# A change to a kernel

A Trainium2 kernel in raw Bass. Each change is traced through the code before it is run; then its result is given, and at the end why.

## The inputs

From the reference program:

~~~python
kernel_name = 'mk_conv_attn_hybrid_d4_conv_nhwc1024_r4_fd8e2f'
~~~

The reference program's inputs, by name, type and shape:

~~~text
x: float32 [8, 16, 16, 256]
L0_conv_w_qkv0: float32 [256, 768]
L0_conv_w_out0: float32 [256, 256]
L0_conv_w_qkv1: float32 [256, 768]
L0_conv_w_out1: float32 [256, 256]
L1_conv_qkv_w: float32 [256, 768]
L1_conv_qkv_b: float32 [768]
L1_conv_proj_w: float32 [256, 256]
L1_conv_proj_b: float32 [256]
L1_conv_rel_pos_h: float32 [111, 16]
L1_conv_rel_pos_w: float32 [55, 16]
L2_attn_wq: float32 [256, 256]
L2_attn_bq: float32 [256]
L2_attn_wk: float32 [256, 256]
L2_attn_bk: float32 [256]
L2_attn_wv: float32 [256, 256]
L2_attn_bv: float32 [256]
L2_attn_wo: float32 [256, 256]
L2_attn_bo: float32 [256]
L2_attn_gamma: float32 [256]
L2_attn_beta: float32 [256]
L2_ffn_Wg: float32 [8, 256]
L2_ffn_gate_bank: float32 [8, 256, 256]
L2_ffn_up_bank: float32 [8, 256, 256]
L2_ffn_down_bank: float32 [8, 256, 256]
L3_attn_w_attn: float32 [256, 768]
L3_attn_b_attn: float32 [768]
L3_attn_w_proj: float32 [256, 256]
L3_attn_b_proj: float32 [256]
L3_ffn_Wg: float32 [8, 256]
L3_ffn_routing_bias: float32 [8]
L3_ffn_W1: float32 [8, 682, 256]
L3_ffn_W2: float32 [8, 682, 256]
L3_ffn_W3: float32 [8, 256, 682]
L3_ffn_Ws1: float32 [682, 256]
L3_ffn_Ws2: float32 [682, 256]
L3_ffn_Ws3: float32 [256, 682]
~~~

## The kernel

This version passes the check below. Parts that the changes do not touch are left out, as marked.

~~~python
from contextlib import ExitStack
import concourse.bass as bass
import numpy as np
from concourse import mybir
F32, R32, BF16 = mybir.dt.float32, mybir.dt.float32r, mybir.dt.bfloat16
ALU = mybir.AluOpType
ACT = mybir.ActivationFunctionType
AX = mybir.AxisListType
P = 128
IMAGES, SIDE, D = 8, 16, 256
SEQ = SIDE * SIDE
TOKENS = IMAGES * SEQ
TILES = TOKENS // P
KD = D // P
HEADS, DH = 16, 16
BLOCK = 512
BLOCKS = TOKENS // BLOCK
GROUP = 8
PAIRS = [(0, 0), (1, 0), (2, 0), (0, 1), (1, 1), (0, 2)]
STACK = len(PAIRS) * DH
SHIFT = 2
class Phase:
    def __init__(self, nc, name):
        self.nc, self.name, self.ctx, self.sems = nc, name, ExitStack(), []
    def sem(self, name):
        s = self.ctx.enter_context(self.nc.semaphore(f"{self.name}_{name}"))
        self.sems.append(s)
        return s
    def sbuf(self, name, shape, dt=F32):
        return self.ctx.enter_context(self.nc.sbuf_tensor(f"{self.name}_{name}", shape, dt))
    def __enter__(self):
        return self
    def __exit__(self, *e):
        if e[0] is None:
# ... lines 35 to 40 left out
class Chain:
    def __init__(self, eng, sem):
        self.eng, self.sem, self.n = eng, sem, 0
    def __call__(self, ins):
        self.n += 1
        ins.then_inc(self.sem, 1)
        self.eng.wait_ge(self.sem, self.n)
def split_matmuls(eng, out, lhs, rhs, n_k):
    terms = [(k, a, b) for k in range(n_k) for a, b in ((0, 0), (0, 1), (1, 0))]
    for i, (k, a, b) in enumerate(terms):
# ... lines 51 to 58 left out
def normalise(nc, G, name, norm, eps=1e-5):
    X, U, RT, ident, ps = G["X"], G["U"], G["RT"], G["ident"], G["psum"]
    gn = norm == "group"
    with Phase(nc, name) as ph:
# ... lines 63 to 70 left out
        transposed, evacuated, stats = ph.sem("transposed"), ph.sem("evacuated"), ph.sem("stats")
        group_in, group_out, var_ready, std_ready = (ph.sem("group_in"), ph.sem("group_out"),
                                                     ph.sem("var_ready"), ph.sem("std_ready"))
        chain, normed = ph.sem("chain"), ph.sem("normed")
# ... lines 75 to 78 left out
        with nc.Block() as block:
# ... lines 80 to 108 left out
            def _(dve):
# ... lines 110 to 121 left out
                if gn:
# ... lines 123 to 128 left out
                    link(dve.tensor_tensor(VE[:], ME[:, 1, :], TM[:], ALU.subtract))
# ... lines 130 to 134 left out
                for t in range(TILES):
                    if gn:
                        b, k = t // KD, t % KD
                        dst = RT[:, k, b * SEQ:(b + 1) * SEQ]
                        dve.tensor_scalar(dst, dst, mean(t), RS[:, t:t + 1], ALU.subtract, ALU.mult)\
                           .then_inc(normed, 1)
                    else:
                        dve.tensor_scalar(U[:, t, :], X[:, t, :], mean(t), RS[:, t:t + 1],
                                          ALU.subtract, ALU.mult).then_inc(normed, 1)
def project(nc, G, name, wqkv, bias, by_columns, vt, scr_q, scr_k, scr_v=None):
    RT, QF, KF, ps = G["RT"], G["QF"], G["KF"], G["psum"]
    with Phase(nc, name) as ph:
        WR = ph.sbuf("w_raw", [P, KD, 3 * D])
        WS = ph.sbuf("w_split", [P, 2, KD, 3 * D], R32)
        XS = ph.sbuf("x_split", [P, 2, 2, KD, BLOCK], R32)
        PT = ph.sbuf("parts", [P, 4, 3, BLOCK], BF16)
        R1 = ph.sbuf("rest", [P, 4, BLOCK])
        BQK = ph.sbuf("bias_qk", [P, 4])
        BV = ph.sbuf("bias_v", [P, 2, D])
        loaded, w_hi, w_lo = ph.sem("loaded"), ph.sem("w_hi"), ph.sem("w_lo")
        x_hi, x_lo = ph.sem("x_hi"), ph.sem("x_lo")
        qk_done, f_ready, part1, rest1, part2, part3 = (
            ph.sem(s) for s in ("qk_done", "f_ready", "part1", "rest1", "part2", "part3"))
        v_done, v_ready = ph.sem("v_done"), ph.sem("v_ready")
        spilled = [ph.sem(f"spilled{u}") for u in range(4)]
        v_spilled = ph.sem("v_spilled")
# ... lines 161 to 169 left out
        with nc.Block() as block:
            @block.sync
            def _(sp):
                col = 0
                for w in wqkv:
                    n = w.shape[1]
                    sp.dma_start(WR[:, :, col:col + n], w.rearrange("(k p) n -> p k n", p=P)).then_inc(loaded, 16)
                    col += n
                if bias:
# ... lines 179 to 182 left out
                    for i in range(2):
                        sp.dma_start(BV[:, i, :], bv.partition_broadcast(P)).then_inc(loaded, 16)
                for n in range(BLOCKS):
                    for u in range(4):
                        sp.wait_ge(part3, 4 * n + u + 1)
                        dst = (scr_q, scr_k)[u // 2][:, (u % 2) * P:(u % 2 + 1) * P, n * BLOCK:(n + 1) * BLOCK]
                        sp.dma_start(dst.rearrange("a p n -> p a n"), PT[:, u, :, :]).then_inc(spilled[u], 16)
                if scr_v is not None:
# ... lines 191 to 193 left out
                for u in range(4):
                    sp.wait_ge(spilled[u], 16 * BLOCKS)
            @block.tensor
            def _(pe):
                pe.wait_ge(w_hi, 1)
                pe.wait_ge(w_lo, 1)
                for n in range(BLOCKS):
# ... lines 201 to 203 left out
                    for u in range(4):
                        if n:
                            pe.wait_ge(f_ready, 4 * (n - 1) + u + 1)
                        split_matmuls(pe, ps[:, u, :], lambda a, k: WS[:, a, k, u * P:(u + 1) * P],
                                      lambda a, k: XS[:, s, a, k, :], KD).then_inc(qk_done, 1)
                    for h in range(2):
                        if n:
                            pe.wait_ge(v_ready, 2 * (n - 1) + h + 1)
                        for j in range(2):
                            t0 = (2 * h + j) * P
                            last = split_matmuls(pe, ps[:, 4 + h, j * D:(j + 1) * D],
                                                 lambda a, k: XS[:, s, a, k, t0:t0 + P],
                                                 lambda a, k: WS[:, a, k, 2 * D:3 * D], KD)
# ... lines 217 to 235 left out
            def _(dve):
# ... lines 237 to 245 left out
                dve.tensor_copy(WS[:, 0], WR[:]).then_inc(w_hi, 1)
                dve.wait_ge(w_hi, 1)
                dve.tensor_tensor(WS[:, 1], WR[:], WS[:, 0], ALU.subtract).then_inc(w_lo, 1)
                for n in range(BLOCKS):
                    for u in range(4):
                        dve.wait_ge(f_ready, 4 * n + u + 1)
                        if n:
                            dve.wait_ge(spilled[u], 16 * n)
                        dve.tensor_copy(PT[:, u, 0, :], feat(u, n)).then_inc(part1, 1)
                    if n + 2 < BLOCKS:
                        split_block(n + 2)
                    for u in range(4):
                        dve.wait_ge(rest1, 4 * n + u + 1)
                        dve.tensor_copy(PT[:, u, 1, :], R1[:, u, :]).then_inc(part2, 1)
                        dve.wait_ge(part2, 4 * n + u + 1)
                        dve.tensor_tensor(PT[:, u, 2, :], R1[:, u, :], PT[:, u, 1, :], ALU.subtract).then_inc(part3, 1)
# ... lines 262 to 267 left out
            def _(pool):
                def split_block(n):
                    pool.wait_ge(x_hi, n + 1)
                    for src, split in blocks(n):
                        last = pool.tensor_tensor(split(1), src, split(0), ALU.subtract)
# ... lines 273 to 275 left out
                for n in range(BLOCKS):
                    for u in range(4):
                        pool.wait_ge(part1, 4 * n + u + 1)
                        if n:
                            pool.wait_ge(part3, 4 * (n - 1) + u + 1)
                        pool.tensor_tensor(R1[:, u, :], feat(u, n), PT[:, u, 0, :], ALU.subtract).then_inc(rest1, 1)
                    if n + 2 < BLOCKS:
                        split_block(n + 2)
def attend(nc, G, name, kind, vt, scr_q, scr_k, wo, bo=None, scr_v=None, scr_r=None, by_columns=False):
    X, U, ident, ps, masks = G["X"], G["U"], G["ident"], G["psum"], G["mask"]
    softmax, rel, rows = kind != "linear", kind == "rel", kind == "rows"
    K = STACK + SHIFT if softmax else STACK
    RING = 3
    PR = 8
    UNITS = 16
    PER_BANK = 1 if softmax else 2
    ST_BANKS = 2 if softmax else 4
    TURNS = UNITS // PER_BANK
    with Phase(nc, name) as ph:
        QS = ph.sbuf("q_stack", [P, RING, HEADS, SEQ], BF16)
        KS = ph.sbuf("k_stack", [P, RING, HEADS, SEQ], BF16)
        RL = ph.sbuf("rel_stack", [P, RING, HEADS, SEQ], BF16) if rel else None
        VS = ph.sbuf("v_image", [P, 2, UNITS, 32])
        QK = ph.sbuf("staged", [STACK, 2, HEADS, SEQ], BF16) if rows else None
        VG = ph.sbuf("v_rows", [P, 2, 2, UNITS, DH]) if rows else None
        PB = ph.sbuf("probs", [P, PR, 2, SEQ])
        CR = ph.sbuf("context_raw", [P, 4, SEQ])
        CN = ph.sbuf("context", [P, 2, D])
        CT = ph.sbuf("context_t", [P, 2, KD, SEQ], R32)
        IV = ph.sbuf("inv_sum", [P, 2, HEADS])
        MX = ph.sbuf("maxima", [P, 2, 2, 8])
        MR = ph.sbuf("max_rows", [8, 2, 2, SEQ], BF16)
        WR = ph.sbuf("wo_raw", [P, KD, D])
        WS = ph.sbuf("wo_split", [P, 2, KD, D], R32)
        BO = ph.sbuf("bo", [P, D])
        names = ["w_loaded", "w_hi", "w_lo", "stacked", "v_loaded", "v_copied", "s_done", "s_used", "max_turned",
                 "neg_hi", "max_ready", "max_placed", "st_done", "probs", "pv_done", "cr_ready", "c_turned",
                 "inv_ready", "cn_ready", "cn_turned", "ct_hi", "ct_lo", "out_done", "x_ready", "setup", "biased", "permuted", "sp_steps"]
        S = {n: ph.sem(n) for n in names}
        n_stack = 2 * len(PAIRS) + (6 if rel else 0)
        per_half = 16 * 2
        def st_bank(u):
            if softmax:
                return ps[:, 2 + u % 2, :].rearrange("p (t q) -> p t q", t=2)
            return ps[:, u // 2 % 4, :].rearrange("p (u t q) -> p u t q", u=2, t=2)
        def s_bank(u):
            return ps[:, u % 2, :].rearrange("p (t k) -> p t k", t=2)
        def cols(stack, r, b, u, tile, width):
            return stack[0:r, b % RING, u, tile * P:tile * P + width]
        def index(b, n, k=0):
            return b * n + k
# ... lines 327 to 335 stand in the diff
                def load_v(b):
                    if not (isinstance(b, int) and b == 0):
                        hold(S["v_loaded"], b * 256)
                    for h in range(HEADS):
                        src = scr_v[bass.ds(b * SEQ, SEQ), h * DH:(h + 1) * DH].rearrange("(g s) d -> s g d", s=DH)
                        sp.dma_start(VG[(h % 8) * DH:(h % 8 + 1) * DH, b % 2, h // 8, :, :], src).then_inc(S["v_loaded"], 16)
                def stack(b):
                    if not (isinstance(b, int) and b == 0):
                        hold(S["stacked"], index(b, 16 * n_stack))
                        if rows:
                            hold(S["permuted"], b * 2)
                    for i, (a, c) in enumerate(PAIRS):
                        for j, (scr, part) in enumerate(((scr_q, a), (scr_k, c))):
                            src = scr[part, :, bass.ds(b * SEQ, SEQ)].rearrange("(h c) t -> c h t", c=DH)
                            r = slice(i * DH, (i + 1) * DH)
                            dst = QK[r, j, :, :] if rows else (QS, KS)[j][r, b % RING, :, :]
                            sp.dma_start(dst, src).then_inc(S["stacked"], 16)
                    if rel:
                        for i in range(6):
                            src = scr_r[i, :, bass.ds(b * SEQ, SEQ)].rearrange("(h c) t -> c h t", c=DH)
                            sp.dma_start(RL[i * DH:(i + 1) * DH, b % RING, :, :], src).then_inc(S["stacked"], 16)
                def place_max(b, half):
                    hold(S["max_ready"], index(b, 2, half + 1))
                    if not (isinstance(b, int) and b == 0 and half == 0):
                        hold(S["max_placed"], index(b, 2 * per_half, half * per_half))
                    for part in range(2):
                        row = QS[STACK + part:STACK + part + 1, b % RING, half * 8:half * 8 + 8, :]
                        sp.dma_start(row, MR[:, half, part, :]).then_inc(S["max_placed"], 16)
                def step(i, stacks=True, values=True, ahead=True):
                    if softmax:
                        place_max(i, 1)
                    if rows and values:
                        hold(S["v_copied"], index(i, 4, 4))
                        load_v(i + 2)
                    if softmax and ahead:
                        place_max(i + 1, 0)
                    if stacks:
                        if not rows:
# ... lines 374 to 379 stand in the diff
                if softmax:
                    place_max(0, 0)
                if rows:
                    load_v(1)
                stack(2)
                with sp.Fori(0, IMAGES - 3) as i:
                    step(i)
                step(IMAGES - 3, stacks=False)
                step(IMAGES - 2, stacks=False, values=False)
                step(IMAGES - 1, stacks=False, values=False, ahead=False)
            @block.tensor
            def _(pe):
                def stack_there(b):
                    if rows:
                        pe.wait_ge(S["permuted"], index(b, 2, 2))
                    else:
                        pe.wait_ge(S["stacked"], index(b, 16 * n_stack, 16 * n_stack))
                def scores_for_max(b, u):
                    pe.wait_ge(S["s_used"], index(b, UNITS, u + 1))
                    for t in range(2):
                        last = pe.matmul(s_bank(u)[:, t, :], cols(QS, STACK, b, u, t, P),
                                         cols(KS, STACK, b, u, 0, SEQ), start=True, stop=not rel)
                        if rel:
                            last = pe.matmul(s_bank(u)[:, t, :], cols(RL, STACK, b, u, t, P),
                                             G["where"][0:STACK, :], start=False, stop=True)
                    last.then_inc(S["s_done"], 1)
                def turn_max(b, half):
                    pe.wait_ge(S["s_used"], index(b, UNITS, 8 * half + 8 + 2))
# ... lines 408 to 412 left out
                def scores(b, u):
                    if u % PER_BANK == 0:
                        pe.wait_ge(S["probs"], index(b, TURNS, u // PER_BANK + 1))
                    if softmax and u % 8 == 0:
                        pe.wait_ge(S["max_placed"], index(b, 2 * per_half, (u // 8 + 1) * per_half))
                    for t in range(2):
                        if softmax:
                            last = pe.matmul(st_bank(u)[:, t, :], cols(KS, K, b, u, t, P), cols(QS, K, b, u, 0, SEQ),
                                             start=True, stop=not rel)
                            if rel:
                                last = pe.matmul(st_bank(u)[:, t, :], G["where"][0:STACK, t * P:(t + 1) * P],
                                                 cols(RL, STACK, b, u, 0, SEQ), start=False, stop=True)
                        else:
                            last = pe.matmul(st_bank(u)[:, u % 2, t, :], cols(KS, K, b, u, t, P), cols(QS, K, b, u, t, P),
# ... lines 427 to 429 left out
                def values(b, quad, k):
                    if not rows and k % 2 == 0:
                        return
                    if k < 2 and (k == 0 or not rows):
                        if quad % 2 == 0:
                            pe.wait_ge(S["cr_ready"], index(b, 2, quad // 2 + 1))
                        pe.wait_ge(S["v_copied"], index(b, 4, quad + 1))
                    n = k + 1 if rows else 4
                    pe.wait_ge(S["probs"], index(b, TURNS, (4 * quad + n) // PER_BANK + ST_BANKS))
                    bank = ps[:, 4, :]
                    for t in range(2) if rows else (k // 2,):
                        for j in range(4):
                            u = 4 * quad + (k if rows else j)
                            col = slice(32 * j, 32 * j + 32)
                            if rows:
                                pv = PB[:, u % PR, t, :].rearrange("p (a j s) -> p j a s", j=4, s=DH)[:, j]
                                out = bank[col, (u % 8) * 64:(u % 8) * 64 + 64]
                                last = pe.matmul(out, VS[:, t, u, :], pv, start=t == 0, stop=t == 1)
                            elif softmax:
                                out = bank[col, (quad % 2) * SEQ:(quad % 2 + 1) * SEQ]
                                last = pe.matmul(out, VS[:, t, u, :], PB[:, u % PR, t, :], start=t == 0, stop=t == 1)
                            else:
                                out = bank[col, (quad % 2) * SEQ + t * P:(quad % 2) * SEQ + (t + 1) * P]
                                last = pe.matmul(out, VS[:, t, u, :], PB[:, u % PR, t, 0:P], start=True, stop=True)
# ... lines 454 to 471 left out
                def project_out(b):
                    pe.wait_ge(S["ct_hi"], b + 1)
                    pe.wait_ge(S["ct_lo"], b + 1 + 1)
                    for t in range(2):
                        last = split_matmuls(pe, ps[:, 6, t * D:(t + 1) * D],
                                             lambda a, k: CT[:, a, k, t * P:(t + 1) * P],
                                             lambda a, k: WS[:, a, k, :], KD)
                    last.then_inc(S["out_done"], 1)
                def step(i, first=False, ahead=True):
                    for u in range(UNITS):
                        if softmax and ahead:
                            if u == 0:
                                stack_there(i + 1)
                            scores_for_max(i + 1, u)
                        elif u == 0:
                            stack_there(i)
                        scores(i, u)
                        if u >= 4:
                            values(i, u // 4 - 1, u % 4)
                        elif not first:
                            values(i - 1, 3, u)
                        if softmax and u == 1:
                            turn_max(i, 1)
                        if softmax and ahead and u == 9:
                            turn_max(i + 1, 0)
                        if not first and u in (6, 7):
                            turn_context(i - 1, u - 6)
                        if not first and u == 10:
# ... lines 500 to 515 stand in the diff
                step(last, ahead=False)
                for k in range(4):
                    values(last, 3, k)
                turn_context(last, 0)
                turn_context(last, 1)
                turn_normed(last)
                project_out(last)
            @block.scalar
            def _(act):
                act.sem_inc(S["cr_ready"], 1)
                def copy_context(b, half):
                    act.wait_ge(S["pv_done"], index(b, 4, 2 * half + 2))
                    if half == 0:
                        act.wait_ge(S["c_turned"], index(b, 2, 1))
                    bank = ps[:, 4, :]
                    if rows:
                        src = bank.rearrange("p (g a s) -> p a g s", a=4, s=DH)
                        dst = CR[:, :, half * P:(half + 1) * P].rearrange("p a (g s) -> p a g s", s=DH)
                        act.activation(dst, src, ACT.Copy).then_inc(S["cr_ready"], 1)
                    elif by_columns:
                        for a in range(2):
                            src = bank[:, a * SEQ:(a + 1) * SEQ].rearrange("p (x y) -> p x y", y=SIDE)
                            dst = CR[:, 2 * half + a, :].rearrange("p (y x) -> p x y", x=SIDE)
                            last = act.activation(dst, src, ACT.Copy)
# ... lines 540 to 547 left out
                def step(i, first=False):
                    for u in range(UNITS):
                        if not first and u == 4:
                            copy_context(i - 1, 1)
                        if u == 12:
                            copy_context(i, 0)
                        if not first and u == 13:
                            split_context(i - 1)
                        if softmax:
                            act.wait_ge(S["st_done"], index(i, UNITS, u + 1))
                            if not (first and u < PR) and u % 4 == 0:
                                act.wait_ge(S["pv_done"], index(i, 4, u // 4 - 1))
                            act.activation(PB[:, u % PR], st_bank(u), ACT.Exp, scale=0.25).then_inc(S["probs"], 1)
                if softmax:
                    act.sem_inc(S["probs"], ST_BANKS)
                step(0, first=True)
                with act.Fori(1, IMAGES) as i:
                    step(i)
                copy_context(IMAGES - 1, 1)
                split_context(IMAGES - 1)
            @block.vector
            def _(dve):
                dve.sem_inc(S["s_used"], 2)
                dve.sem_inc(S["ct_lo"], 1)
                dve.sem_inc(S["x_ready"], 1)
                dve.sem_inc(S["c_turned"], 1)
# ... lines 574 to 588 stand in the diff
                    dve.tensor_copy(words[0].rearrange("p g (h s) -> p g h s", s=DH // 2),
                                    words[1].rearrange("p h (g s) -> p g h s", s=DH // 2)).then_inc(S["permuted"], 1)
                def maxima(b, u):
                    dve.wait_ge(S["s_done"], index(b, UNITS, u + 1))
                    dve.tensor_reduce(MX[:, u // 8, :, u % 8], s_bank(u), AX.X, ALU.max).then_inc(S["s_used"], 1)
                def split_max(b, half, first=False):
                    dve.wait_ge(S["max_turned"], index(b, 2, half + 1))
                    if not first:
                        dve.wait_ge(S["max_placed"], index(b, 2 * per_half, (half - 1) * per_half))
                    bank = ps[0:8, 7, half * SEQ:(half + 1) * SEQ]
                    dve.tensor_scalar(MR[:, half, 0, :], bank, -1.0, None, ALU.mult).then_inc(S["neg_hi"], 1)
                    dve.wait_ge(S["neg_hi"], index(b, 2, half + 1))
                    dve.scalar_tensor_tensor(MR[:, half, 1, :], bank, -1.0, MR[:, half, 0, :], ALU.mult,
                                             ALU.subtract).then_inc(S["max_ready"], 1)
                def mask(b, u):
                    dve.wait_ge(S["st_done"], index(b, TURNS, u // 2 + 1))
                    dve.tensor_tensor(PB[:, u % PR:u % PR + 2, :, 0:P], st_bank(u),
                                      masks[:].unsqueeze(1).to_broadcast([P, 2, 2, P]), ALU.mult).then_inc(S["probs"], 1)
                def normalise_context(b, t):
                    dve.wait_ge(S["c_turned"], index(b, 2, t + 2))
                    src = ps[:, 5 + t, :].rearrange("p (h e) -> p h e", e=32)
                    dst = CN[:, t, :].rearrange("p (h e) -> p h e", e=DH)
                    if softmax:
                        dve.reciprocal(IV[:, t, :], src[:, :, DH]).then_inc(S["inv_ready"], 1)
                        dve.wait_ge(S["inv_ready"], index(b, 2, t + 1))
                        dve.tensor_tensor(dst, src[:, :, 0:DH], IV[:, t, :].unsqueeze(2).to_broadcast([P, HEADS, DH]),
                                          ALU.mult).then_inc(S["cn_ready"], 1)
                    else:
                        dve.tensor_copy(dst, src[:, :, 0:DH]).then_inc(S["cn_ready"], 1)
                def split_context(b):
                    dve.wait_ge(S["ct_hi"], b + 1)
                    dve.tensor_tensor(CT[:, 1], ps[:, 5, :].rearrange("p (k t) -> p k t", k=KD), CT[:, 0],
                                      ALU.subtract).then_inc(S["ct_lo"], 1)
                def add_out(b):
                    dve.wait_ge(S["out_done"], b + 2)
                    dst = (U if rows else X)[:, bass.ds(2 * b, 2), :]
                    dve.tensor_tensor(dst, ps[:, 6, :].rearrange("p (t n) -> p t n", t=2), dst,
                                      ALU.add).then_inc(S["x_ready"], 1)
                def step(i, first=False, ahead=True, more=True):
                    for u in range(UNITS):
                        if softmax and ahead:
                            maxima(i + 1, u)
                            if u == 10:
                                split_max(i + 1, 0)
                        if softmax and u == 2:
                            split_max(i, 1, first=first)
                        if not softmax:
                            if not (first and u < PR) and u % 4 == 0:
                                dve.wait_ge(S["pv_done"], index(i, 4, u // 4 - 1))
                            if u % 2 == 0:
                                mask(i, u)
                        if rows and more and u in (11, 13):
                            permute(i + 2, u // 13)
                        if not first and u == 8:
                            normalise_context(i - 1, 0)
                            normalise_context(i - 1, 1)
                        if not first and u == 12:
# ... lines 646 to 653 stand in the diff
                if softmax:
                    for u in range(UNITS):
                        maxima(0, u)
                        if u == 10:
                            split_max(0, 0, first=True)
# ... lines 659 to 665 stand in the diff
                step(IMAGES - 1, ahead=False, more=False)
                last = IMAGES - 1
                normalise_context(last, 0)
                normalise_context(last, 1)
                split_context(last)
                add_out(last)
            @block.gpsimd
            def _(pool):
                def copy_v(b, quad):
                    dst = VS[:, :, 4 * quad:4 * quad + 4, 0:DH]
                    if rows:
                        if quad == 0:
                            pool.wait_ge(S["v_loaded"], index(b, 256, 256))
                        for t in range(2):
                            last = pool.tensor_copy(dst[:, t], VG[:, b % 2, t, 4 * quad:4 * quad + 4])
                    else:
# ... lines 682 to 696 stand in the diff
                        copy_v(b, quad)
def relative(nc, G, name, rel_h, rel_w, scr_r):
    QF, ps = G["QF"], G["psum"]
# ... lines 700 to 710 stand in the diff
        def into(u, axis, g):
            x = F[:, u % 2, :].rearrange("p (b y x) -> p b y x", y=SIDE, x=SIDE)
            if axis == 0:
                return x[:, :, 4 * g:4 * g + 4, :].rearrange("p b q o -> p q b o")
            return x[:, :, :, 4 * g:4 * g + 4].rearrange("p b o q -> p q b o")
# ... lines 716 to 735 stand in the diff
                            pe.wait_ge(ready, 4 * (u - 2) + g + 1)
                        for q in range(4 * g, 4 * g + 4):
                            out = ps[:, bank, (q % 4) * P:(q % 4 + 1) * P]
                            last = pe.matmul(out, T[:, axis, q, :], queries(t, axis, q), start=True, stop=True)
                        last.then_inc(done, 1)
            @block.scalar
# ... lines 742 to 748 stand in the diff
                        for q in range(4):
                            last = act.activation(into(u, axis, g)[:, q], src[:, q], ACT.Copy, scale=4.0)
# ... lines 751 to 773 stand in the diff
    with Phase(nc, name) as ph:
        WG = ph.sbuf("wg", [P, KD, n_exp])
        BG = ph.sbuf("bias", [P, n_exp])
        LT = ph.sbuf("logits_t", [n_exp, TOKENS])
        L = ph.sbuf("logits", [P, TILES, n_exp])
        CMP = ph.sbuf("compared", [P, TILES, n_exp, n_exp])
        EQ = ph.sbuf("equal", [P, TILES, n_exp, n_exp])
        RK = ph.sbuf("rank", [P, TILES, n_exp])
        MK = ph.sbuf("mask", [P, TILES, n_exp])
        MX = ph.sbuf("max", [P, TILES])
        EX = ph.sbuf("exp", [P, TILES, n_exp])
        loaded, done, ready, turned, chain, shifted, exped = (
            ph.sem(s) for s in ("loaded", "done", "ready", "turned", "chain", "shifted", "exped"))
        w_loaded, w_hi, w_lo, x_hi, x_lo = (ph.sem(s) for s in ("w_loaded", "w_hi", "w_lo", "x_hi", "x_lo"))
        full = [P, TILES, n_exp, n_exp]
        with nc.Block() as block:
            @block.sync
            def _(sp):
                sp.dma_start(WR[:], w0).then_inc(w_loaded, 16)
                sp.dma_start(WG[:], wg).then_inc(loaded, 16)
                if bias is not None:
                    sp.dma_start(BG[:], bias.partition_broadcast(P)).then_inc(loaded, 16)
            @block.tensor
            def _(pe):
                pe.wait_ge(loaded, 16 * (1 + (bias is not None)))
                for n in range(BLOCKS):
# ... lines 800 to 802 left out
                    last.then_inc(done, 1)
                pe.wait_ge(ready, BLOCKS)
# ... lines 805 to 809 left out
            def _(act):
                act.wait_ge(w_loaded, 16)
                act.activation(WS[:, 0, 0], WR[:], ACT.Copy).then_inc(w_hi, 1)
                for n in range(BLOCKS):
                    act.wait_ge(done, n + 1)
                    act.activation(LT[:, n * BLOCK:(n + 1) * BLOCK], ps[0:n_exp, n, :], ACT.Copy).then_inc(ready, 1)
                if softmax:
# ... lines 817 to 819 left out
            def _(dve):
# ... lines 821 to 823 left out
                dve.tensor_tensor(XS[:, 1], RT[:], XS[:, 0], ALU.subtract).then_inc(x_lo, 1)
                dve.wait_ge(turned, 1)
                link(dve.tensor_copy(L[:], ps[:, 4, 0:TILES * n_exp].rearrange("p (t e) -> p t e", e=n_exp)))
                if bias is not None:
# ... lines 828 to 840 left out
                dst = GW[:, :, first_col:first_col + n_exp]
                if not softmax:
                    link(dve.tensor_copy(dst, MK[:]))
                    return
                link(dve.tensor_reduce(MX[:], L[:], AX.X, ALU.max))
                dve.tensor_tensor(EX[:], L[:], MX[:].unsqueeze(2).to_broadcast([P, TILES, n_exp]),
                                  ALU.subtract).then_inc(shifted, 1)
# ... lines 848 to 851 left out
                link(dve.tensor_tensor(dst, EX[:], MX[:].unsqueeze(2).to_broadcast([P, TILES, n_exp]), ALU.mult))
            @block.gpsimd
            def _(pool):
                pool.wait_ge(w_hi, 1)
                pool.tensor_tensor(WS[:, 0, 1], WR[:], WS[:, 0, 0], ALU.subtract).then_inc(w_lo, 1)
def experts(nc, G, name, w, n_exp, n_h):
    X, GW, ps = G["X"], G["GW"], G["psum"]
    WR, WS, XS = G["w_raw"], G["w_split"], G["x_split"]
# ... lines 860 to 865 left out
    with Phase(nc, name) as ph:
# ... lines 867 to 869 left out
        names = ["loaded", "w_hi", "w_split", "up_done", "silu", "hidden", "g_hi", "g_lo",
                 "used", "added", "sp_steps", "pe_steps"]
        S = {n: ph.sem(n) for n in names}
        TT = BLOCK // P
        def up(r, a, k, m, which):
            o = which * W1 + k * n_h * P + m * P
            return WS[:, r, a, o:o + P]
        def down(r, a, m):
            o = 2 * W1 + m * D
            return WS[:, r, a, o:o + D]
# ... lines 880 to 887 left out
        with nc.Block() as block:
            @block.sync
            def _(sp):
                sp.dma_start(WR[:], w[1]).then_inc(S["loaded"], 16)
                with sp.Fori(2, n_exp) as e:
                    sp.wait_ge(S["w_split"], PARTS * e - PARTS)
                    sp.sem_inc(S["sp_steps"], 1)
                    sp.dma_start(WR[:], w[bass.ds(e, 1)].rearrange("o p n -> (o p) n")).then_inc(S["loaded"], 16)
            @block.tensor
            def _(pe):
# ... lines 898 to 904 left out
                def use_hidden(e, r, n, m):
                    pe.wait_ge(S["g_lo"], (e * BLOCKS + n) * n_h + m + 1)
                    for t in range(TT):
                        if m == 0:
                            pe.wait_ge(S["added"], (e * BLOCKS + n) * TT + t + 1)
                        for i, (a, b) in enumerate(((0, 0), (0, 1), (1, 0))):
# ... lines 911 to 931 left out
            def _(act):
                def steps(e, r, n, splits):
                    for m in range(n_h):
# ... lines 935 to 937 left out
                        if m == LAG - 1 and splits:
# ... lines 939 to 942 left out
                            act.activation(WS[:, 1 - r, 0, q], WR[:, q], ACT.Copy).then_inc(S["w_hi"], 1)
# ... lines 944 to 949 left out
            def _(dve):
# ... lines 951 to 958 left out
                def steps(e, n, before):
                    first = before is None
# ... lines 961 to 980 left out
            def _(pool):
                def steps(e, r, n, splits):
                    for m in range(n_h):
                        pool.wait_ge(S["g_hi"], (e * BLOCKS + n) * n_h + m + 1)
                        pool.tensor_tensor(GS[:, 1, m % RG], GF[:, m % 2], GS[:, 0, m % RG],
                                           ALU.subtract).then_inc(S["g_lo"], 1)
                        if m == LAG - 1 and splits:
                            pool.wait_ge(S["w_hi"], e * PARTS + n + 1)
                            q = bass.ds(n * PART, PART)
                            pool.tensor_tensor(WS[:, 1 - r, 1, q], WR[:, q], WS[:, 1 - r, 0, q],
                                               ALU.subtract).then_inc(S["w_split"], 1)
# ... lines 992 to 996 left out
def program(nc, A, out, stop=None):
    scr = {n: nc.dram_tensor(f"scr_{n}", [3, D, TOKENS], BF16, kind="Internal").ap() for n in ("q0", "k0", "q1", "k1")}
    scr["r"] = nc.dram_tensor("scr_r", [6, D, TOKENS], BF16, kind="Internal").ap()
    scr["v"] = nc.dram_tensor("scr_v", [TOKENS, D], F32, kind="Internal").ap()
    with ExitStack() as ctx:
        def sb(name, shape, dt=F32):
            return ctx.enter_context(nc.sbuf_tensor(name, shape, dt))
        G = {"X": sb("x_tokens", [P, TILES, D]), "U": sb("u_tokens", [P, TILES, D]), "ident": sb("ident", [P, P]),
             "group_avg": sb("group_avg", [P, P]), "mask": sb("mask", [P, 2, P]),
             "where": sb("where", [STACK, SEQ], BF16), "before": sb("before", [P, 8, 8])}
        G["psum"] = ctx.enter_context(nc.psum_tensor("psum", [P, 8, 512], F32))
        X = G["X"]
        with Phase(nc, "load") as ph:
            where32 = ph.sbuf("where32", [STACK, SEQ])
            loaded, cast = ph.sem("loaded"), ph.sem("cast")
# ... lines 1012 to 1028 left out
        def attention_inputs():
            part = ExitStack()
            for n in ("RT", "QF", "KF"):
                G[n] = part.enter_context(nc.sbuf_tensor(f"{n}_{nc.next_id()}", [P, KD, TOKENS], F32))
# ... lines 1033 to 1047 left out
        attend(nc, G, "a2", "rel", G["v0"], scr["q0"], scr["k0"], A["L1_conv_proj_w"], A["L1_conv_proj_b"], scr_r=scr["r"])
# ... lines 1049 to 1054 left out
        attend(nc, G, "a3", "rows", G["v0"], scr["q0"], scr["k0"], A["L2_attn_wo"], A["L2_attn_bo"], scr_v=scr["v"])
# ... lines 1056 to 1059 left out
        def feed_forward(n, wg, bias, n_exp, top, first_col, softmax, w, n_h):
            with ExitStack() as part:
                G["GW"] = part.enter_context(nc.sbuf_tensor(f"gates{n}", [P, TILES, first_col + n_exp], F32))
                G["RT"] = part.enter_context(nc.sbuf_tensor(f"x_norm{n}", [P, KD, TOKENS], F32))
                G["x_split"] = part.enter_context(nc.sbuf_tensor(f"x_split{n}", [P, 2, KD, TOKENS], R32))
                G["w_raw"] = part.enter_context(nc.sbuf_tensor(f"w_raw{n}", [P, w.shape[2]], F32))
                G["w_split"] = part.enter_context(nc.sbuf_tensor(f"w_split{n}", [P, 2, 2, w.shape[2]], R32))
                normalise(nc, G, f"n{n}", "layer")
                route(nc, G, f"g{n}", wg, bias, n_exp, top, first_col, softmax, w[0])
# ... lines 1069 to 1083 left out
def store(nc, G, out):
    with Phase(nc, "store") as ph:
        stored = ph.sem("stored")
# ... lines 1087 to 1091 left out
def affine_norm(nc, G, name, gamma, beta, eps=1e-5):
    X, U = G["X"], G["U"]
    with Phase(nc, name) as ph:
# ... lines 1095 to 1098 left out
        loaded, chain, var_ready, std_ready, normed, scaled = (
            ph.sem(s) for s in ("loaded", "chain", "var_ready", "std_ready", "normed", "scaled"))
        with nc.Block() as block:
            @block.sync
            def _(sp):
                for i, v in enumerate((gamma, beta)):
                    sp.dma_start(GB[:, i, :], v.partition_broadcast(P)).then_inc(loaded, 16)
# ... lines 1106 to 1110 left out
            def _(dve):
# ... lines 1112 to 1120 left out
                for t in range(TILES):
                    link(dve.tensor_scalar(U[:, t, :], U[:, t, :], MV[:, t, 0:1], RS[:, t:t + 1], ALU.subtract, ALU.mult))
# ... lines 1123 to 1132 left out
def layouts(inputs):
# ... lines 1134 to 1136 left out
    out["rel_h"] = a["L1_conv_rel_pos_h"].T[:, dist]
    out["rel_w"] = a["L1_conv_rel_pos_w"].T[:, dist]
# ... lines 1139 to 1141 left out
    same = (i[:, None] // SIDE == i[None, :] // SIDE).astype(np.float32) / SIDE
    out["c_mask"] = np.stack([same, same], axis=1)
# ... lines 1144 to 1148 left out
    for n in ("L2_ffn_Wg", "L3_ffn_Wg"):
        out[n] = a[n].T.reshape(KD, P, -1).transpose(1, 0, 2)
# ... lines 1151 to 1155 left out
def expert_layout(w1, w2, w3):
# ... lines 1157 to 1161 left out
    return np.concatenate(ups + [down], axis=2)
# ... lines 1163 to 1172 left out
~~~

## The check

Each version is built for the chip and then run in the instruction-level simulator with its race detector on. The run must end, and the outputs must be finite and agree with the reference within bounds. A version can fail by a data race, a semaphore race, a deadlock, NaN or inf, wrong values, a read of memory that it has not written, or a refusal by the build. The simulator fills memory that was never written with NaN and refuses most reads of bytes that still belong to an earlier tile. The race detector takes semaphore waits and drains, with what follows from them, as order. Queue order serves between TensorE's matmuls and transposes, except in the row-tile case below; on another engine it does not order a compute instruction's write after an earlier compute instruction's read, whatever the distance. It also counts as data races, when nothing orders them, two engines on one PSUM bank and 32-partition quadrant, reads included; two matmuls from different row tiles of one tiling mode into one bank and quadrant; and two Pool instructions in which different Q7 cores both read or both write the same 16 partitions, the cores being counted from each operand's start partition. A wait on an engine's compute instruction covers its earlier compute instructions. Most reads of SBUF or PSUM bytes last written under another tensor's name are refused, padding included.

## Change 1, to the kernel above

~~~diff
--- before.py
+++ after.py
@@ -327,9 +327,6 @@
         with nc.Block() as block:
             @block.sync
             def _(sp):
-                sp.dma_start(WR[:], wo.rearrange("(k p) n -> p k n", p=P)).then_inc(S["w_loaded"], 16)
-                if bo is not None:
-                    sp.dma_start(BO[:], bo.partition_broadcast(P)).then_inc(S["w_loaded"], 16)
                 def hold(sem, value):
                     sp.wait_ge(sem, value)
                     sp.sem_inc(S["sp_steps"], 1)
@@ -374,6 +371,9 @@
                             hold(S["st_done"], index(i, TURNS, TURNS))
                         stack(i + 3)
                 stack(0)
+                sp.dma_start(WR[:], wo.rearrange("(k p) n -> p k n", p=P)).then_inc(S["w_loaded"], 16)
+                if bo is not None:
+                    sp.dma_start(BO[:], bo.partition_broadcast(P)).then_inc(S["w_loaded"], 16)
                 if rows:
                     load_v(0)
                 stack(1)
@@ -500,16 +500,15 @@
                             turn_normed(i - 1)
                         if not first and u == 14:
                             project_out(i - 1)
-                pe.wait_ge(S["setup"], 5)
-                pe.wait_ge(S["w_hi"], 1)
-                pe.wait_ge(S["w_lo"], 1)
                 stack_there(0)
                 if softmax:
                     for u in range(UNITS):
                         scores_for_max(0, u)
                         if u == 9:
                             turn_max(0, 0)
+                pe.wait_ge(S["setup"], RING + 2 if softmax else 2)
                 step(0, first=True)
+                pe.wait_ge(S["w_lo"], 1)
                 with pe.Fori(1, IMAGES - 1) as i:
                     step(i)
                 last = IMAGES - 1
@@ -574,15 +573,11 @@
                 dve.sem_inc(S["out_done"], 1)
                 if not softmax:
                     dve.sem_inc(S["probs"], ST_BANKS)
-                for r in range(RING):
-                    dve.memset(KS[STACK:STACK + SHIFT, r], 1.0).then_inc(S["setup"], 1)
-                dve.memset(VS[:, :, :, DH:32], 0.0).then_inc(S["setup"], 1)
-                dve.wait_ge(S["setup"], 4)
-                dve.memset(VS[:, :, :, DH:DH + 1], 1.0).then_inc(S["setup"], 1)
-                dve.wait_ge(S["w_loaded"], 16 * (1 + (bo is not None)))
-                dve.tensor_copy(WS[:, 0], WR[:]).then_inc(S["w_hi"], 1)
-                dve.wait_ge(S["w_hi"], 1)
-                dve.tensor_tensor(WS[:, 1], WR[:], WS[:, 0], ALU.subtract).then_inc(S["w_lo"], 1)
+                def split_weights():
+                    dve.wait_ge(S["w_loaded"], 16 * (1 + (bo is not None)))
+                    dve.tensor_copy(WS[:, 0], WR[:]).then_inc(S["w_hi"], 1)
+                    dve.wait_ge(S["w_hi"], 1)
+                    dve.tensor_tensor(WS[:, 1], WR[:], WS[:, 0], ALU.subtract).then_inc(S["w_lo"], 1)
                 def permute(b, j):
                     dve.wait_ge(S["stacked"], index(b, 16 * n_stack, 16 * n_stack))
                     words = [t.bitcast(mybir.dt.int32) for t in ((QS, KS)[j][0:STACK, b % RING], QK[:, j])]
@@ -646,8 +641,6 @@
                             split_context(i - 1)
                     if not first:
                         add_out(i - 1)
-                if bo is not None:
-                    dve.wait_ge(S["biased"], 1)
                 if rows:
                     permute(0, 0)
                     permute(0, 1)
@@ -659,7 +652,10 @@
                 if rows:
                     permute(1, 0)
                     permute(1, 1)
+                split_weights()
                 step(0, first=True)
+                if bo is not None:
+                    dve.wait_ge(S["biased"], 1)
                 with dve.Fori(1, IMAGES - 2) as i:
                     step(i)
                 step(IMAGES - 2, more=False)
@@ -682,15 +678,20 @@
                         src = vt[:, bass.ds(2 * b, 2), 4 * quad * DH:4 * (quad + 1) * DH]
                         last = pool.tensor_copy(dst, src.rearrange("p t (h e) -> p t h e", e=DH))
                     last.then_inc(S["v_copied"], 1)
+                pool.memset(VS[:, :, :, DH:32], 0.0).then_inc(S["setup"], 1)
+                pool.wait_ge(S["setup"], 1)
+                pool.memset(VS[:, :, :, DH:DH + 1], 1.0).then_inc(S["setup"], 1)
+                if softmax:
+                    for r in range(RING):
+                        pool.memset(KS[STACK:STACK + SHIFT, r], 1.0).then_inc(S["setup"], 1)
+                for quad in range(4):
+                    copy_v(0, quad)
                 if bo is not None:
                     pool.wait_ge(S["w_loaded"], 32)
                     for t in range(TILES):
                         dst = (U if rows else X)[:, t, :]
                         last = pool.tensor_tensor(dst, dst, BO[:], ALU.add)
                     last.then_inc(S["biased"], 1)
-                pool.wait_ge(S["setup"], 5)
-                for quad in range(4):
-                    copy_v(0, quad)
                 with pool.Fori(1, IMAGES) as b:
                     for quad in range(4):
                         pool.wait_ge(S["pv_done"], b * 4 - 3 + quad)
@@ -700,11 +701,18 @@
     with Phase(nc, name) as ph:
         T = ph.sbuf("tables", [P, 2, SIDE, P])
         F = ph.sbuf("rel", [P, 2, TOKENS])
-        R1 = ph.sbuf("rest", [P, TOKENS])
-        PT = ph.sbuf("parts", [P, 3, TOKENS], BF16)
-        zeroed, placed, done, ready = ph.sem("zeroed"), ph.sem("placed"), ph.sem("done"), ph.sem("ready")
-        part1, rest1, part2, part3, spilled = (ph.sem(s) for s in ("part1", "rest1", "part2", "part3", "spilled"))
+        HALF = TOKENS // 2
+        SLOTS = 4
+        R1 = ph.sbuf("rest", [P, 2, HALF])
+        PT = ph.sbuf("parts", [P, SLOTS, 3, HALF], BF16)
+        zeroed, done, ready = ph.sem("zeroed"), ph.sem("done"), ph.sem("ready")
+        placed = [ph.sem(f"placed{axis}") for axis in range(2)]
+        part1, rest1, part2, part3 = (ph.sem(s) for s in ("part1", "rest1", "part2", "part3"))
+        spilled = [ph.sem(f"spilled{i}") for i in range(SLOTS)]
         UNITS = [(axis, t) for axis in range(2) for t in range(KD)]
+        HALVES = 2 * len(UNITS)
+        def rel_half(c):
+            return F[:, c // 2 % 2, c % 2 * HALF:(c % 2 + 1) * HALF]
         def queries(t, axis, q):
             x = QF[:, t, :].rearrange("p (b y x) -> p b y x", y=SIDE, x=SIDE)
             return x[:, :, q, :] if axis == 0 else x[:, :, :, q]
@@ -716,20 +724,22 @@
         with nc.Block() as block:
             @block.sync
             def _(sp):
-                sp.wait_ge(zeroed, 1)
+                sp.wait_ge(zeroed, 2)
                 for axis, table in enumerate((rel_h, rel_w)):
                     for j in range(8):
                         rows = slice(j * DH, (j + 1) * DH)
-                        sp.dma_start(T[rows, axis, :, rows], table).then_inc(placed, 16)
-                for u, (axis, t) in enumerate(UNITS):
-                    sp.wait_ge(part3, u + 1)
-                    dst = scr_r[3 * axis:3 * axis + 3, t * P:(t + 1) * P, :].rearrange("a p n -> p a n")
-                    sp.dma_start(dst, PT[:]).then_inc(spilled, 16)
-                    sp.wait_ge(spilled, 16 * (u + 1))
+                        sp.dma_start(T[rows, axis, :, rows], table).then_inc(placed[axis], 16)
+                for c in range(HALVES):
+                    axis, t = UNITS[c // 2]
+                    sp.wait_ge(part3, c + 1)
+                    dst = scr_r[3 * axis:3 * axis + 3, t * P:(t + 1) * P, c % 2 * HALF:(c % 2 + 1) * HALF]
+                    sp.dma_start(dst.rearrange("a p n -> p a n"), PT[:, c % SLOTS]).then_inc(spilled[c % SLOTS], 16)
+                for s in spilled:
+                    sp.wait_ge(s, 16 * HALVES // SLOTS)
             @block.tensor
             def _(pe):
-                pe.wait_ge(placed, 16 * 16)
                 for u, (axis, t) in enumerate(UNITS):
+                    pe.wait_ge(placed[axis], 16 * 8)
                     for g in range(4):
                         bank = 4 * (u % 2) + g
                         if u >= 2:
@@ -742,7 +752,7 @@
             def _(act):
                 for u, (axis, t) in enumerate(UNITS):
                     if u >= 2:
-                        act.wait_ge(rest1, u - 1)
+                        act.wait_ge(rest1, 2 * (u - 1))
                     for g in range(4):
                         act.wait_ge(done, 4 * u + g + 1)
                         src = ps[:, 4 * (u % 2) + g, :].rearrange("p (q b o) -> p q b o", b=IMAGES, o=SIDE)
@@ -751,23 +761,29 @@
                         last.then_inc(ready, 1)
             @block.vector
             def _(dve):
-                dve.memset(T[:].rearrange("p a q m -> p (a q m)"), 0.0).then_inc(zeroed, 1)
-                for u in range(len(UNITS)):
-                    dve.wait_ge(ready, 4 * u + 4)
-                    if u:
-                        dve.wait_ge(spilled, 16 * u)
-                    dve.tensor_copy(PT[:, 0, :], F[:, u % 2, :]).then_inc(part1, 1)
-                    dve.wait_ge(rest1, u + 1)
-                    dve.tensor_copy(PT[:, 1, :], R1[:]).then_inc(part2, 1)
-                    dve.wait_ge(part2, u + 1)
-                    dve.tensor_tensor(PT[:, 2, :], R1[:], PT[:, 1, :], ALU.subtract).then_inc(part3, 1)
+                dve.memset(T[:, 0].rearrange("p q m -> p (q m)"), 0.0).then_inc(zeroed, 1)
+                def finish(c):
+                    dve.wait_ge(rest1, c + 1)
+                    dve.tensor_copy(PT[:, c % SLOTS, 1], R1[:, c % 2]).then_inc(part2, 1)
+                    dve.wait_ge(part2, c + 1)
+                    dve.tensor_tensor(PT[:, c % SLOTS, 2], R1[:, c % 2], PT[:, c % SLOTS, 1],
+                                      ALU.subtract).then_inc(part3, 1)
+                for c in range(HALVES):
+                    dve.wait_ge(ready, 4 * (c // 2) + 4)
+                    if c >= SLOTS:
+                        dve.wait_ge(spilled[c % SLOTS], 16 * (c // SLOTS))
+                    dve.tensor_copy(PT[:, c % SLOTS, 0], rel_half(c)).then_inc(part1, 1)
+                    if c:
+                        finish(c - 1)
+                finish(HALVES - 1)
             @block.gpsimd
             def _(pool):
-                for u in range(len(UNITS)):
-                    pool.wait_ge(part1, u + 1)
-                    if u:
-                        pool.wait_ge(part3, u)
-                    pool.tensor_tensor(R1[:], F[:, u % 2, :], PT[:, 0, :], ALU.subtract).then_inc(rest1, 1)
+                pool.memset(T[:, 1].rearrange("p q m -> p (q m)"), 0.0).then_inc(zeroed, 1)
+                for c in range(HALVES):
+                    pool.wait_ge(part1, c + 1)
+                    if c >= 2:
+                        pool.wait_ge(part3, c - 1)
+                    pool.tensor_tensor(R1[:, c % 2], rel_half(c), PT[:, c % SLOTS, 0], ALU.subtract).then_inc(rest1, 1)
 def route(nc, G, name, wg, bias, n_exp, top, first_col, softmax, w0):
     RT, GW, ident, ps = G["RT"], G["GW"], G["ident"], G["psum"]
     WR, WS, XS = G["w_raw"], G["w_split"], G["x_split"]
~~~

### Trace

**Step 1. The hunks.**
- H1/H2 (SP, `attend`): the `WR`/`BO` loads on `w_loaded` move behind `stack(0)`.
- H3 (PE): `setup >= 5` becomes `RING + 2 if softmax else 2`, placed after the `scores_for_max(0, u)` loop. The `w_hi` wait goes and the `w_lo` wait moves after `step(0)`.
- H4 (DVE): the `KS`/`VS` memsets leave and the `WS` split becomes `split_weights()`.
- H5/H6 (DVE): `split_weights()` is called before `step(0)`; `biased >= 1` moves after it.
- H7 (Pool): memsets of `VS` and `KS[96:98]` on `setup`; `copy_v(0, ·)` moves before the bias add; the wait `setup >= 5` goes.
- H8 to H12 (`relative`): `R1` [P,2,1024], `PT` [P,4,3,1024] bf16, `placed[2]`, `spilled[4]`, 8 halves, the `T` memset split between DVE and Pool, and new `rest1`/`part3` counts.

**Step 2. The weight loads.** `w_loaded` gets 16 or 32, and DVE waits for `16 * (1 + (bo is not None))`, the full count. Pool waits for 32 with `bo`. `stack(0)` has no hold for the integer `b == 0`, so the loads issue at once. PE reads `WS` only in `project_out`, which `step(0, first=True)` skips. `pe.wait_ge(S["w_lo"], 1)` stands before the loop. It covers DVE's earlier `w_hi` copy, so the dropped wait loses nothing.

**Step 3. A cycle through `split_weights`?** It waits only on `w_loaded` and `w_hi`. SP issues those loads before any `hold`, so no engine is waited on in a circle.

**Step 4. `biased`.** DVE touches `X`/`U` in `add_out`, guarded by `if not first`. The first call is `add_out(0)` in the loop trip i=1, after the moved wait. Pool reaches the bias add after `copy_v(0, ·)`, which needs at most `v_loaded >= 256`, and `load_v(0)` has no hold. No cycle forms.

**Step 5. `setup` counts.** Softmax gives 2 + 3 = 5 = `RING + 2`; linear gives 2. All increments now come from Pool in one stream. `setup >= 1` can be met only by the first memset, since the second sits behind that wait.
- `scores_for_max` uses `cols(KS, STACK, ...)`, rows 0:96, so it does not read the memset rows 96:98.
- `scores` (K = 98) and `values` (`VS[:, t, u, :]`) first run in `step(0)`, after the wait.
- The `stack` DMAs and `permute` write `KS` rows 0:96, disjoint from 96:98.
- Both targets are SBUF, legal for GpSimd, and the start partition 96 is a quadrant start.

**Step 6. Pool's neighbours in H7.** The check counts two Pool instructions as racing when different Q7 cores both write the same 16 partitions, with cores counted from each operand's start partition. The sequence is:
1. `memset(VS[:, :, :, DH:32])`, start 0, then `wait_ge(setup, 1)`.
2. `memset(VS[:, :, :, DH:DH + 1])`, start 0, 128 partitions: partitions 96 to 111 fall to core 96/16 = 6.
3. `memset(KS[STACK:STACK + SHIFT, r])`, with `STACK` = 6·16 = 96: the start partition is 96, so partitions 96 and 97 fall to core 0.
4. `copy_v(0, quad)`: `dst` starts at partition 0, so core 6 writes 96 to 111 again.

Does a wait order 2 before 3? None stands between them: the only `setup` wait is before 2. Both instructions write the block 96 to 111, one from core 6 and the other from core 0.

Does a wait order 3 before 4? The removed `pool.wait_ge(S["setup"], 5)` stood there. The non-`rows` branch of `copy_v` shows no wait. The `rows` branch waits on `v_loaded`, a DMA count that has nothing to do with the memsets.

The Trainium skill, "GPSIMD Engine Reference", states that consecutive Pool instructions are no barrier between Q7 cores: each core starts its share of the next instruction as soon as it finishes its own. The stated rule speaks of partitions, not bytes, so the distinct tensors `VS` and `KS` do not clear it. The pair is unordered on every schedule in each softmax `attend`, and `"a2"` (rel) and `"a3"` (rows) are both softmax. This is a data race.

**Step 7. `relative`, the zeroing.** `zeroed` gets one increment from DVE and one from Pool, and SP waits for 2, the full total. `T[:, 0]` and `T[:, 1]` are disjoint bytes written by different engines. The Pool memset starts at partition 0, as its later `tensor_tensor` operands do. `placed[axis]` gets 8·16 = 128, and PE waits for `16 * 8`; the full count covers both memsets through SP.

**Step 8. The `F` slots.** `rel_half(c)` gives c=0: `F[:,0,0:1024]`, c=1: `F[:,0,1024:]`, c=2 and 3: slot 1, c=4: slot 0 again, c=7: slot 1, upper half. The reader waits for `ready >= 4*(c//2)+4`, which is 4, 4, 8, 8, …, 16, 16, and `ready` ends at 16. ACT at u=2 overwrites slot 0 after `rest1 >= 2`, which means Pool has read halves 0 and 1, each behind `part1`, so DVE's reads are covered too. At u=3 it waits for `rest1 >= 4`, covering halves 2 and 3. Slot reuse is closed.

**Step 9. `R1` and `PT`.**
- Pool at c writes `R1[:, c % 2]` after `part3 >= c - 1`. At c=2 that is `finish(0)`, the last reader of slot 0; at c=7 it is `part3 >= 6`, `finish(5)`, slot 1.
- DVE order is copy0, copy1, finish0, copy2, finish1, …, copy7, finish6, finish7. `finish(1)` needs `rest1 >= 2`, which needs only `part1 >= 2`. Pool c=2 needs `part1 >= 3` and `part3 >= 1`, both issued earlier.
- At c=4, `spilled[0] >= 16` needs `part3 >= 1`. At c=7, `spilled[3] >= 16` needs `finish(3)`, issued in trip 4.
- `finish(4)` rewrites `PT[:, 0, 1:3]` after that same `spilled[0]` wait. Each slot has one DMA in flight.
- The final wait is `16 * 8 // 4` = 32, two DMAs per slot.

A cycle through ACT? DVE c=4 needs `ready >= 12`, and ACT u=2 needs `rest1 >= 2`, reached long before. DVE c=6 needs ACT u=3, which needs `rest1 >= 4`, so Pool c=3, which needs `part3 >= 2` from trip 2. All waits can be met.

**Step 10. Shapes and space.** The `dst` for c is `scr_r[3·axis:+3, t·128:+128, half]`, shaped [128,3,1024] to match `PT[:, slot]`; 8 halves cover the whole [6,256,2048] tensor. `R1` stays at 8192 B per partition and `PT` grows from 12288 B to 24576 B. The resident total cannot be formed, since lines 1033 to 1047 are left out.

**Step 11. Weighing.** The `relative` rewrite and the moved waits on `w_lo`, `biased` and `setup` close on printed lines. The fault left is in step 6: the `KS[96:98]` memsets, counted to core 0, run unordered beside full-partition Pool writes to `VS`, where core 6 holds partitions 96 to 111. It is met in the first softmax `attend`, on every schedule. The forecast is a data race between Pool instructions.

Verdict before the run: it fails with a data race (chance of passing: 22 in 100).

### Result

The version failed with a data race.

~~~text
RaceCondition: Serialization hazard (Pool instruction with Q7 core 6 writing SBUF partitions 96-111 then Pool instruction with Q7 core 0 writing SBUF partitions 96-111): the earlier instruction is Pool instruction #148 and engine Pool is only synchronized with Pool instructions through #147 when the current instruction issues; two Q7 cores both reading, or both writing, the same 16 SBUF partitions at the same time can corrupt data and hang the Pool engine (seen on trn2 hardware). Make the Pool engine wait for the earlier instruction's completion before it issues the current one.
Earlier instruction:
I-6889 :  PL Memset wait:S[a2_setup]>=1 out=[dt.float32@a2_v_image_set+16:[[1024, 128], [32, 32]]] mode=Const constant=1065353216  update:S[a2_setup]++1
Current instruction:
I-6890 :  PL Memset out=[dt.bfloat16@a2_k_stack_set+1179648:[[12288, 2], [1, 4096]]] mode=Const constant=16256  update:S[a2_setup]++1
~~~

## Trying a fix

Step 6 found it: I-6889, Pool #148, is the memset of `VS[:, :, :, DH:DH + 1]` with core 6 on partitions 96-111; I-6890 is the first `KS` memset, from core 0. Pool was synchronized only through #147. Both edges of the `KS` memsets need a `setup` wait.

~~~diff
--- before.py
+++ after.py
@@ -683,6 +683,8 @@
                 pool.memset(VS[:, :, :, DH:DH + 1], 1.0).then_inc(S["setup"], 1)
                 if softmax:
+                    pool.wait_ge(S["setup"], 2)
                     for r in range(RING):
                         pool.memset(KS[STACK:STACK + SHIFT, r], 1.0).then_inc(S["setup"], 1)
+                    pool.wait_ge(S["setup"], RING + 2)
                 for quad in range(4):
                     copy_v(0, quad)
~~~

`setup >= 2` covers both `VS` memsets before core 0 writes, and `setup >= RING + 2`, which is 5, covers the three `KS` memsets before `copy_v`. The `KS` memsets share core 0. Only Pool's own earlier instructions raise these counts, so no cycle forms, and no space is added. The linear branch starts every operand at partition 0. A fault later in `"a2"` or `"a3"`, hidden by this stop, remains the risk. Chance of passing: 88 in 100.

The patched version passed the check.

The run confirms that both added waits together pass the check; the patched version was not run on a chip. They cure the fault, since each waits for completion of the Pool writes before it. The patch keeps the memsets on Pool and gives up only the overlap of Q7 cores at the two edges of the `KS` memsets. The second wait was not tested alone, and the printed code shows no other place to mend.

## Why change 1 failed

The deciding rule comes from the message and the check's description: two Pool instructions in which different Q7 cores both read or both write the same 16 partitions need a wait or an explicit drain between them, whatever the bytes, with cores counted from the start partition.

Before the change these memsets ran on DVE, and Pool's `copy_v(0, ·)` stood behind `pool.wait_ge(S["setup"], 5)`.

The message reports possible corruption and hangs on trn2.

The trace in hindsight. Step 6 decided it, and its first pair is the one in the message. Step 1 miscounts the hunks: the diff has eleven, so those of `relative` are H8 to H11, not H12. The second pair of step 6, `KS` memsets against `copy_v(0, ·)`, is not reported by any run; the patched version closes it with `pool.wait_ge(S["setup"], RING + 2)`. The pass of that version also settles, for the build and the simulator, the space total that step 10 left open. Which call is step 11's "first softmax `attend`" depends on left-out lines; the message names phase `a2`.

To carry over. When memsets or copies move onto Pool, compare each operand's start partition with those of the neighbouring Pool instructions. Where different starts make different Q7 cores both read or both write the same 16 partitions, as with writes starting at 96 and at 0 here, look for a completion wait between them, even when the tensors differ.
